# A change to a kernel

A Trainium2 kernel in raw Bass. Each change is traced through the code before it is run; then its result is given, and at the end why.

## The inputs

The reference program's inputs, by name, type and shape:

~~~text
L0_attn_x: float32 [4, 512, 128]
L0_attn_Wq: float32 [128, 128]
L0_attn_Wk: float32 [128, 128]
L0_attn_Wv: float32 [128, 128]
L0_attn_Wg: float32 [128, 128]
L0_attn_Wgk1: float32 [128, 16]
L0_attn_Wgk2: float32 [16, 128]
L0_attn_bgk2: float32 [128]
L0_attn_gamma: float32 [128]
L0_attn_beta: float32 [128]
L0_attn_Wout: float32 [128, 128]
L0_ffn_w1_w: float32 [512, 128]
L0_ffn_w1_s: float32 [512]
L0_ffn_w2_w: float32 [512, 128]
L0_ffn_w2_s: float32 [512]
L0_ffn_h1_w: float32 [512, 512]
L0_ffn_h1_s: float32 [512]
L0_ffn_h2_w: float32 [512, 512]
L0_ffn_h2_s: float32 [512]
L0_ffn_w3_w: float32 [128, 512]
L0_ffn_w3_s: float32 [128]
~~~

## The kernel

This version passes the check below. Parts that the changes do not touch are left out, as marked.

~~~python
from contextlib import ExitStack
import concourse.bass as bass
from concourse import mybir
P = 128
F32 = mybir.dt.float32
F32R = mybir.dt.float32r
ALU = mybir.AluOpType
ACT = mybir.ActivationFunctionType
EPS = 1e-5
GATE_SCALE = 1.0 / 16.0
SILU_SET, GELU_SET = "silu_and_others", "gelu_and_others"
def gla_ffn_kernel(nc, x, xT0, proj, gk1T, gk2, bias, cols, Wout, w12T, hT, w3T, out):
    B, L, HID = x.shape
    RANK = gk1T.shape[0]
    D_HID = w12T.shape[2]
    HEADS = 16
    DH = HID // HEADS
    TILES = L // P
    OB = D_HID // P
    assert HID == P and L == 512 and DH == 8 and OB == 4
    with ExitStack() as ctx:
        def sb(name, shape, dt=F32):
            return ctx.enter_context(nc.sbuf_tensor(name, shape, dt))
        def sem(name):
            return ctx.enter_context(nc.semaphore(name))
        def arena(name, nbytes, *tensors):
            base = -(-nc.sbuf_base // 32) * 32
            slab = sb(name, [P, nbytes // 4])
            return [nc.alloc_sbuf_tensor_at(n, shape, dt, offset=base + off) for n, shape, dt, off in tensors]
        ROW = L * 4
        x_hi, x_lo, f1_hi, f1_lo = arena(
            "place_f1", 2 * B * ROW, ("x_hi", [P, B, L], F32R, 0), ("x_lo", [P, B, L], F32R, B * ROW),
            ("f1_hi", [P, OB, L], F32R, 0), ("f1_lo", [P, OB, L], F32R, OB * ROW))
# ... lines 34 to 42 stand in the diff
        proj_lo = sb("proj_lo", [P, 5, HID], F32R)
        wgk1T = sb("wgk1T", [RANK, HID])
        bias_row = sb("bias_row", [1, HID])
        bias_hi = sb("bias_hi", [1, HID], F32R)
        bias_lo = sb("bias_lo", [1, HID], F32R)
        wgk2 = sb("wgk2", [RANK, HID])
        wout = sb("wout", [P, HID])
        wout_beta = sb("wout_beta", [P, HID])
        VECS = 4 * OB + 3
        vec_cols = sb("vec_cols", [P, VECS])
        scales = vec_cols[:, 0:4 * OB].rearrange("p (n o) -> p n o", o=OB)
        w3_col, gamma_col, beta_col = (vec_cols[:, 4 * OB + n:4 * OB + n + 1] for n in range(3))
        w12_hi = sb("w12_hi", [P, 2, D_HID], F32R)
        w12_lo = sb("w12_lo", [P, 2, D_HID], F32R)
        h_hi = sb("h_hi", [P, 2, OB, D_HID], F32R)
        h_lo = sb("h_lo", [P, 2, OB, D_HID], F32R)
        w3_hi = sb("w3_hi", [P, OB, HID], F32R)
        w3_lo = sb("w3_lo", [P, OB, HID], F32R)
        ident = sb("ident", [P, P])
        center = sb("center", [P, P])
        lo_sums = sb("lo_sums", [P, 6])
        lo_any = sb("lo_any", [P, 6])
# ... lines 65 to 81 stand in the diff
        og = sb("og", [P, L])
        r_stats = sb("r_stats", [P, TILES, 6])
        r_mv = sb("r_mv", [P, TILES, 2])
        r_var = sb("r_var", [P, TILES])
# ... lines 86 to 90 left out
        ones_row, yT = arena("place_yT", ROW, ("ones_row", [1, L], F32R, 0), ("yT", [P, L], F32, 0))
        e_stats = sb("e_stats", [P, TILES, 6])
        e_mv = sb("e_mv", [P, TILES, 2])
        e_var = sb("e_var", [P, TILES])
        e_rstd = sb("e_rstd", [P, TILES])
        GATE = ctx.enter_context(nc.psum_tensor("gate_now", [P, L], F32))
        S = [ctx.enter_context(nc.psum_tensor(f"state{i}", [P, L], F32)) for i in range(2)]
# ... lines 98 to 105 stand in the diff
        kv_w_loaded = sem("kv_w_loaded")
        gk_loaded = sem("gk_loaded")
        bias_hi_ready = sem("bias_hi_ready")
        bias_lo_ready = sem("bias_lo_ready")
        qg_w_loaded = sem("qg_w_loaded")
        vecs_loaded = sem("vecs_loaded")
        wout_loaded = sem("wout_loaded")
        w12_loaded = sem("w12_loaded")
        h1_loaded = sem("h1_loaded")
        h2_loaded = sem("h2_loaded")
        w3_loaded = sem("w3_loaded")
        consts_zero = sem("consts_zero")
        consts_ready = sem("consts_ready")
        ones_row_ready = sem("ones_row_ready")
        proj_hi_ready = sem("proj_hi_ready")
        proj_lo_ready = sem("proj_lo_ready")
        gk12_ready = sem("gk12_ready")
        w12_hi_loaded = sem("w12_hi_loaded")
        h1_hi_loaded = sem("h1_hi_loaded")
        h2_hi_loaded = sem("h2_hi_loaded")
        w3_hi_loaded = sem("w3_hi_loaded")
# ... lines 127 to 135 left out
        x_hi_ready = sem("x_hi_ready")
        x_lo_ready = sem("x_lo_ready")
        k_ready = sem("k_ready")
        q_ready = sem("q_ready")
# ... lines 140 to 145 stand in the diff
        silu_g_ready = sem("silu_g_ready")
        z_abs_ready = sem("z_abs_ready")
        z_exp_ready = sem("z_exp_ready")
        z_ln_ready = sem("z_ln_ready")
        z_log_ready = sem("z_log_ready")
        gate_ready = sem("gate_ready")
        gate_placed = sem("gate_placed")
        u_ready = sem("u_ready")
        scanned = sem("scanned")
        y_ready = sem("y_ready")
        summed = sem("summed")
# ... lines 157 to 159 left out
        o_var_ready = sem("o_var_ready")
# ... lines 161 to 168 left out
        x2_ready = sem("x2_ready")
# ... lines 170 to 194 left out
        x_rows = x.rearrange("b (j p) c -> b p j c", p=P)
        out_rows = out.rearrange("b (j p) c -> b p j c", p=P)
        def tile(j):
            return slice(j * P, (j + 1) * P)
# ... lines 199 to 220 left out
        W3_BANK = F[2]
        def s_bank(k):
            return S[(k + 1) % 2]
# ... lines 224 to 235 stand in the diff
            sp.dma_start(xT0_raw[:], xT0).then_inc(xT0_loaded, 16)
            sp.dma_start(proj_raw[:, 0:2], proj[:, 0:2]).then_inc(kv_w_loaded, 16)
            sp.dma_start(wgk1T[:], gk1T).then_inc(gk_loaded, 16)
# ... lines 239 to 293 stand in the diff
            store_q(2)
            store_k(3)
            store_q(3)
# ... lines 297 to 309 left out
            for h in range(2):
                pair = slice(2 * h, 2 * h + 2)
                sp.wait_ge(out_ready, TILES * (B - 1) + 2 * (h + 1))
                sp.dma_start(out_rows[B - 1][:, pair], out_tok[:, B - 1, pair]).then_inc(out_stored, 16)
            sp.wait_ge(out_stored, 16 * (B + 1))
# ... lines 315 to 340 stand in the diff
                    pool.wait_ge(y_ready, DH * b + k + 1)
                    if k == 1:
                        if b >= 1:
                            pool.wait_ge(centered, b)
                        first = y[:, 0]
                    else:
                        pool.wait_ge(summed, (DH - 3) * b + k - 1)
                        first = o_acc[:]
                    nc.gpsimd.tensor_tensor(o_acc[:], first, y[:, k % 4], ALU.add).then_inc(summed, 1)
# ... lines 350 to 356 left out
            def e_rstd_of(b):
                rstd_of(b, e_var, e_var_ready, e_rstd, e_rstd_ready)
                pool.wait_ge(e_rstd_ready, b + 1)
                pool.wait_ge(e_minus_ready, b + 1)
                if b >= 1:
                    pool.wait_ge(out_ready, TILES * b)
                nc.gpsimd.tensor_tensor(e_shift[:], e_minus[:], e_rstd[:], ALU.mult).then_inc(e_shift_ready, 1)
            def rest(b, layer, o):
                if layer == 0:
                    pool.wait_ge(f1_hi_ready, OB * b + o + 1)
                    pool.wait_ge(f1_ready, OB * b + o + 1)
                else:
                    pool.wait_ge(gelu_ready, 2 * OB * b + OB * (layer - 1) + o + 1)
                hi, lo = hidden[layer]
                nc.gpsimd.tensor_tensor(lo[:, o], full_block(layer, o), hi[:, o].bitcast(F32),
                                        ALU.subtract).then_inc(pool_rested, 1)
            def weight_lo(n):
                raw, hi, lo, (raw_loaded, hi_loaded) = weight_groups[n]
# ... lines 375 to 398 stand in the diff
                outer_products(a, 2)
                rest(a - 1, 0, 0)
                rest(a - 1, 0, 1)
                rest(a - 1, 0, 2)
                sum_over_k(a, (1,))
                outer_products(a, 3)
                rest(a - 1, 1, 0)
# ... lines 406 to 416 stand in the diff
            for o in range(3):
                rest(B - 1, 0, o)
            rest(B - 1, 1, 0)
            rest(B - 1, 1, 1)
            e_rstd_of(B - 2)
            for h in range(2):
                pair = slice(2 * h, 2 * h + 2)
# ... lines 424 to 430 left out
                nc.gpsimd.tensor_tensor(e_shift[:, pair], e_minus[:, pair], e_rstd[:, pair],
                                        ALU.mult).then_inc(e_shift_ready, 1)
        @block.tensor
        def _(pe):
            def three_passes(ps, wh, wl, mh, ml, start=True, stop=True, before_lo=None):
# ... lines 436 to 439 left out
                return nc.tensor.matmul(ps, wh, ml, start=False, stop=stop)
            def transpose_x(b):
                pe.wait_ge(x_loaded[b], 16)
# ... lines 443 to 448 stand in the diff
            def project_z(b):
                pe.wait_ge(proj_lo_ready, 2)
                pe.wait_ge(x_lo_ready, b + 1)
                pe.wait_ge(bias_hi_ready, 1)
                pe.wait_ge(ones_row_ready, 1)
# ... lines 454 to 457 left out
                three_passes(bank, proj_hi[:, 4], proj_lo[:, 4], x_hi[:, b], x_lo[:, b],
                             start=False).then_inc(z_ready, 1)
            def project_k(b):
                project(b, 0, K_BANK[b], k_ready)
# ... lines 462 to 468 stand in the diff
                if b >= 2:
                    pe.wait_ge(e_sum_ready, b - 1)
                pe.wait_ge(y_ready, DH * b + 7)
                nc.tensor.matmul(T[:], center[:], y[:, 2], start=True, stop=False)
                pe.wait_ge(y_ready, DH * b + 8)
                nc.tensor.matmul(T[:], center[:], y[:, 3], start=False, stop=False)
                pe.wait_ge(summed, (DH - 3) * (b + 1))
                nc.tensor.matmul(T[:], center[:], o_acc[:], start=False, stop=True).then_inc(centered, 1)
            def variance_o(b):
                pe.wait_ge(sq_ready, b + 1)
                for j in range(TILES):
                    last = nc.tensor.matmul(S[1][:, j:j + 1], o_sq[:, tile(j)], ones[:], start=True, stop=True)
                last.then_inc(o_var_sum_ready, 1)
            def project_beta(b):
                pe.wait_ge(silu_g_ready, b + 1)
                pe.wait_ge(wout_beta_ready, 1)
                for j in range(TILES):
                    last = nc.tensor.matmul(G_BANK[b][:, tile(j)], silu_g[:, b, tile(j)], wout_beta[:],
                                            start=True, stop=True)
                last.then_inc(beta_part_ready, 1)
            def project_out(b):
                pe.wait_ge(gated, b + 1)
                for j in range(TILES):
                    last = nc.tensor.matmul(S[0][:, tile(j)], og[:, tile(j)], wout[:], start=True, stop=True)
# ... lines 493 to 620 left out
            def rows(with_lo):
# ... lines 622 to 625 left out
                for layer in (1, 2):
                    for o in range(OB):
                        ffn_hidden(B - 1, layer, o, with_lo)
# ... lines 629 to 683 stand in the diff
            pe.wait_ge(exact_ready, 1)
            exact = pe.value_load(exact_flag[0:1, 0:1], min_val=0, max_val=1)
# ... lines 686 to 690 left out
        def _(act):
            def round_x(b):
                if b == 0:
                    act.wait_ge(xT0_loaded, 16)
                    nc.scalar.copy(x_hi[:, 0], xT0_raw[:]).then_inc(x_hi_ready, 1)
                else:
# ... lines 697 to 714 stand in the diff
                    act.wait_ge(z_log_ready, b - 1)
                z = z_a[:, b % 2]
                nc.scalar.activation(z, Z_BANK[b][:], ACT.Abs).then_inc(z_abs_ready, 1)
                act.wait_ge(z_abs_ready, b + 1)
                nc.scalar.activation(z, z, ACT.Exp, scale=-1.0).then_inc(z_exp_ready, 1)
                act.wait_ge(z_exp_ready, b + 1)
# ... lines 721 to 733 stand in the diff
                if b >= 1:
                    act.wait_ge(o_var_sum_ready, b)
                nc.scalar.activation(o_sq[:], T[:], ACT.Square).then_inc(sq_ready, 1)
# ... lines 737 to 739 left out
            def fold_beta():
                act.wait_ge(wout_loaded, 16)
                act.wait_ge(vecs_loaded, 16)
                nc.scalar.activation(wout_beta[:], wout[:], ACT.Identity, scale=beta_col).then_inc(wout_beta_ready, 1)
# ... lines 744 to 773 left out
            def out_normalise(b):
                act.wait_ge(e_rstd_ready, b + 1)
                act.wait_ge(e_shift_ready, b + 1)
                for j in range(TILES):
                    nc.scalar.activation(out_tok[:, b, j], out_tok[:, b, j], ACT.Identity, scale=e_rstd[:, j:j + 1],
                                         bias=e_shift[:, j:j + 1]).then_inc(out_ready, 1)
            def sum_lo(n):
                scratch = full[:, 0:2].rearrange("p n t -> p (n t)")
                _, _, lo, _ = weight_groups[n]
                act.wait_ge(w_lo_ready, n + 1)
                if n >= 1:
                    act.wait_ge(lo_summed, n)
                nc.scalar.activation(scratch[:, 0:lo.shape[1]], lo.bitcast(F32), ACT.Abs,
                                     accum_out=lo_sums[:, n:n + 1]).then_inc(lo_summed, 1)
# ... lines 788 to 796 left out
            def step(a):
                f = a - 1
                ffn_gelu(f, 2, 0)
                if a + 1 < B:
# ... lines 801 to 812 stand in the diff
            round_x(0)
# ... lines 814 to 859 stand in the diff
            first_layer(0)
            for a in range(1, B):
# ... lines 862 to 870 left out
            for h in range(2):
                act.wait_ge(e_rstd_ready, B + h)
                act.wait_ge(e_shift_ready, B + h)
                for j in (2 * h, 2 * h + 1):
                    nc.scalar.activation(out_tok[:, last_row, j], out_tok[:, last_row, j], ACT.Identity,
                                         scale=e_rstd[:, j:j + 1], bias=e_shift[:, j:j + 1]).then_inc(out_ready, 1)
        @block.vector
        def _(dve):
            def rest_of_x(b):
                dve.wait_ge(x_hi_ready, b + 1)
                raw = xT0_raw if b == 0 else X_BANK[b]
                nc.vector.tensor_tensor(x_lo[:, b], raw[:], x_hi[:, b].bitcast(F32),
                                        ALU.subtract).then_inc(x_lo_ready, 1)
            def log_gate(b):
# ... lines 885 to 911 stand in the diff
                for j in range(TILES):
                    nc.vector.bn_stats(stats[:, j], bank[:, tile(j)]).then_inc(stats_ready, 1)
            def mean_and_variance(b, stats, stats_ready, mv, mv_ready, var, var_ready):
                dve.wait_ge(stats_ready, TILES * (b + 1))
                for j in range(TILES):
                    nc.vector.bn_aggr(mv[:, j], stats[:, j]).then_inc(mv_ready, 1)
                dve.wait_ge(mv_ready, TILES * (b + 1))
                nc.vector.tensor_scalar(var[:], mv[:, :, 1], EPS, 1.0, ALU.add, ALU.mult).then_inc(var_ready, 1)
# ... lines 920 to 923 left out
            def add_beta_part(b):
                dve.wait_ge(beta_part_ready, b + 1)
                dve.wait_ge(x_loaded[b], 16)
                row = x_tok[:, b].rearrange("p j c -> p (j c)")
                nc.vector.tensor_tensor(row, G_BANK[b][:], row, ALU.add).then_inc(beta_part_added, 1)
# ... lines 929 to 952 left out
            def rest_of_x2(b):
                dve.wait_ge(x2_hi_ready, b + 1)
                nc.vector.tensor_tensor(x2_lo[:], T[:], x2_hi[:].bitcast(F32), ALU.subtract).then_inc(x2_lo_ready, 1)
            def ffn_product(b, o):
                bank = F[(2 * o + 1) % 4]
                dve.wait_ge(b_ready, OB * b + o + 1)
                dve.wait_ge(silu_a_ready, OB * b + o + 1)
                nc.vector.scalar_tensor_tensor(full_block(0, o), bank[:], scales[:, 1, o:o + 1], full[:, o % SLOTS],
                                               ALU.mult, ALU.mult).then_inc(f1_ready, 1)
            def rest(b, layer, o):
                if (layer, o) in ON_POOL:
                    return
                if layer == 0:
                    dve.wait_ge(f1_hi_ready, OB * b + o + 1)
                else:
                    dve.wait_ge(gelu_ready, 2 * OB * b + OB * (layer - 1) + o + 1)
                hi, lo = hidden[layer]
                nc.vector.tensor_tensor(lo[:, o], full_block(layer, o), hi[:, o].bitcast(F32),
                                        ALU.subtract).then_inc(dve_rested, 1)
# ... lines 972 to 978 left out
            def e_mean_and_variance(b):
                mean_and_variance(b, e_stats, e_stats_ready, e_mv, e_mv_ready, e_var, e_var_ready)
                nc.vector.tensor_scalar(e_minus[:], e_mv[:, :, 0], -1.0, 1.0, ALU.mult,
                                        ALU.mult).then_inc(e_minus_ready, 1)
            def flag_exact():
                dve.wait_ge(lo_count_ready, 1)
                nc.vector.tensor_scalar(exact_flag[:], F[0][0:1, 0:1], 0.0, 1.0, ALU.is_equal,
                                        ALU.mult).then_inc(exact_ready, 1)
            def period(a):
                f = a - 1
                ffn_product(f, 0)
                ffn_product(f, 1)
# ... lines 991 to 998 stand in the diff
                read_out(a, 2)
                if f >= 1:
                    e_statistics(f - 1)
# ... lines 1002 to 1014 stand in the diff
                rest(f, 2, 0)
                rest(f, 2, 1)
# ... lines 1017 to 1027 left out
                if a + 1 < B:
                    read_out(a + 1, 0)
            rest_of_x(0)
            dve.wait_ge(proj_hi_ready, 1)
# ... lines 1032 to 1082 stand in the diff
            last_row = B - 1
            ffn_product(last_row, 0)
            ffn_product(last_row, 1)
# ... lines 1086 to 1094 left out
            for h in range(2):
                pair = slice(2 * h, 2 * h + 2)
# ... lines 1097 to 1111 left out
def laid_out(inputs):
    import numpy as np
    get = {k.split("_", 1)[1]: np.asarray(v) for k, v in inputs.items()}
    D_HID, HID = get["ffn_w1_w"].shape
    OB = D_HID // HID
    x = get["attn_x"]
    proj = np.stack([get[f"attn_{n}"] for n in ("Wk", "Wv", "Wq", "Wg")], axis=1)
    cols = [get[f"ffn_{n}"].reshape(OB, HID) for n in ("w1_s", "w2_s", "h1_s", "h2_s")]
    cols += [get[n].reshape(1, HID) for n in ("ffn_w3_s", "attn_gamma", "attn_beta")]
    hT = [get[f"ffn_{n}"].T.reshape(OB, HID, D_HID) for n in ("h1_w", "h2_w")]
# ... lines 1122 to 1140 left out
~~~

## The check

Each version is built for the chip and then run in the instruction-level simulator with its race detector on. The run must end, and the outputs must be finite and agree with the reference within bounds. A version can fail by a data race, a semaphore race, a deadlock, NaN or inf, wrong values, a read of memory that it has not written, or a refusal by the build. The simulator fills memory that was never written with NaN and refuses most reads of bytes that still belong to an earlier tile.

## Change 1, to the kernel above

~~~diff
--- before.py
+++ after.py
@@ -34,9 +34,15 @@
         h_raw, f2_hi, f2_lo = arena(
             "place_f2", 2 * OB * ROW, ("h_raw", [P, 2, OB, D_HID], F32, 0),
             ("f2_hi", [P, OB, L], F32R, 0), ("f2_lo", [P, OB, L], F32R, OB * ROW))
-        w12_raw, w3_raw, xT0_raw, out_tok = arena(
+        w12_raw, w3_raw, out_tok = arena(
             "place_out", B * ROW, ("w12_raw", [P, 2, D_HID], F32, 0), ("w3_raw", [P, OB, HID], F32, 2 * ROW),
-            ("xT0_raw", [P, L], F32, 3 * ROW), ("out_tok", [P, B, TILES, HID], F32, 0))
+            ("out_tok", [P, B, TILES, HID], F32, 0))
+        rep_f, xT0_raw, y = arena(
+            "place_y", 4 * ROW, ("rep_f", [P, DH, P], F32, 0), ("xT0_raw", [P, L], F32, 3 * ROW), ("y", [P, 4, L], F32, 0))
+        u_tok, k_rep = arena("place_k", DH * ROW, ("u_tok", [P, TILES, DH, P], F32, 0), ("k_rep", [P, DH, L], F32, 0))
+        kv_tok, rep, q_hi, q_lo, q_rep = arena(
+            "place_q", DH * ROW, ("kv_tok", [P, TILES, 2 * HID], F32, 0), ("rep", [P, DH, P], F32R, 2 * ROW),
+            ("q_hi", [P, L], F32R, 4 * ROW), ("q_lo", [P, L], F32R, 5 * ROW), ("q_rep", [P, DH, L], F32, 0))
         proj_raw, o_acc = arena("place_o", ROW, ("proj_raw", [P, 4, HID], F32, 0), ("o_acc", [P, L], F32, 0))
         x_tok = sb("x_tok", [P, B, TILES, HID])
         proj_hi = sb("proj_hi", [P, 5, HID], F32R)
@@ -65,17 +71,14 @@
         exact_flag = sb("exact_flag", [1, 1], mybir.dt.int32)
         ones = sb("ones", [P, 1])
         half_neg = sb("half_neg", [P, TILES])
-        v_own = sb("v_own", [P, B, L])
+        v_own = sb("v_own", [P, B - 1, L])
         kq_own = sb("kq_own", [P, 4, L])
-        k_rep = sb("k_rep", [P, DH, L])
-        q_rep = sb("q_rep", [P, DH, L])
-        k_rows, q_rows = (nc.dram_tensor(n, [B, HEADS, DH * L], F32).ap() for n in ("k_rows", "q_rows"))
+        k_rows, q_rows = (nc.dram_tensor(n, [B - 1, HEADS, DH * L], F32).ap() for n in ("k_rows", "q_rows"))
         silu_g = sb("silu_g", [P, B, L])
         z_a, x2_hi, x2_lo = arena(
             "place_x2", 2 * ROW, ("z_a", [P, 2, L], F32, 0), ("x2_hi", [P, L], F32R, 0), ("x2_lo", [P, L], F32R, ROW))
         gate = sb("gate", [P, B, L])
         u = sb("u", [P, 4, L])
-        y = sb("y", [P, 4, L])
         o_sq = sb("o_sq", [P, L])
         o_var = sb("o_var", [P, TILES])
         o_rstd = sb("o_rstd", [P, TILES])
@@ -98,8 +101,8 @@
         T = ctx.enter_context(nc.psum_tensor("att", [P, L], F32))
         F = [ctx.enter_context(nc.psum_tensor(f"ffn{i}", [P, L], F32)) for i in range(4)]
         x_loaded = [sem(f"x_loaded{b}") for b in range(B)]
-        k_stored = [sem(f"k_stored{b}") for b in range(B)]
-        q_stored = [sem(f"q_stored{b}") for b in range(B)]
+        k_stored = [sem(f"k_stored{b}") for b in range(1, B)]
+        q_stored = [sem(f"q_stored{b}") for b in range(1, B)]
         k_rep_loaded = [sem(f"k_rep_loaded{n}") for n in range(4)]
         q_rep_loaded = [sem(f"q_rep_loaded{n}") for n in range(4)]
         xT0_loaded = sem("xT0_loaded")
@@ -140,6 +143,15 @@
         v_ready = sem("v_ready")
         z_ready = sem("z_ready")
         g_ready = sem("g_ready")
+        rep_ready = sem("rep_ready")
+        kv_ready = sem("kv_ready")
+        kv_copied = sem("kv_copied")
+        q0_ready = sem("q0_ready")
+        q_hi_ready = sem("q_hi_ready")
+        q_lo_ready = sem("q_lo_ready")
+        u_tok_ready = sem("u_tok_ready")
+        uT_ready = sem("uT_ready")
+        q_rep_ready = sem("q_rep_ready")
         k_kept = sem("k_kept")
         q_kept = sem("q_kept")
         v_kept = sem("v_kept")
@@ -224,12 +236,15 @@
         HALVES = (slice(0, L // 2), slice(L // 2, L))
         LAST_W3 = (F[2], F[3])
         LAST_Y = (T, S[0])
-        X_BANK = (None, F[2], F[3], T)
-        K_BANK = (S[0], F[1], F[1], F[1])
-        V_BANK = (F[0], F[2], F[2], F[2])
-        Q_BANK = (F[1], T, F[3], F[3])
-        Z_BANK = (S[1], F[0], F[3], F[0])
+        X_BANK = (None, F[0], F[1], F[2])
+        Z_BANK = (S[1], F[3], F[0], F[1])
+        KV0_BANKS, Q0_BANK = (T, S[0]), GATE
+        Q0_REP, U0 = (GATE, T), S
+        K_BANK = (None, F[2], F[1], F[1])
+        V_BANK = (None, F[3], F[2], F[2])
+        Q_BANK = (None, F[0], F[3], F[3])
         G_BANK = (F[0], F[1], F[2], F[3])
+        U_ON_DVE = (2, 3)
         block = ctx.enter_context(nc.Block())
         @block.sync
         def _(sp):
@@ -239,55 +254,52 @@
             sp.dma_start(wgk2[:], gk2).then_inc(gk_loaded, 16)
             sp.dma_start(bias_row[:], bias).then_inc(gk_loaded, 16)
             sp.dma_start(proj_raw[:, 2:4], proj[:, 2:4]).then_inc(qg_w_loaded, 16)
-            for b in range(1, B):
+            sp.dma_start(x_tok[:, 1], x_rows[1]).then_inc(x_loaded[1], 16)
+            sp.dma_start(w12_raw[:], w12T).then_inc(w12_loaded, 16)
+            for b in range(2, B):
                 sp.dma_start(x_tok[:, b], x_rows[b]).then_inc(x_loaded[b], 16)
-            sp.dma_start(w12_raw[:], w12T).then_inc(w12_loaded, 16)
             sp.dma_start(h_raw[:, 0], hT[:, 0]).then_inc(h1_loaded, 16)
+            sp.dma_start(vec_cols[:], cols).then_inc(vecs_loaded, 16)
+            sp.dma_start(wout[:], Wout).then_inc(wout_loaded, 16)
+            sp.dma_start(h_raw[:, 1], hT[:, 1]).then_inc(h2_loaded, 16)
+            sp.dma_start(w3_raw[:], w3T).then_inc(w3_loaded, 16)
+            sp.dma_start(x_tok[:, 0], x_rows[0]).then_inc(x_loaded[0], 16)
             def store_k(b):
-                sp.wait_ge(k_kept, b + 1)
-                sp.dma_start(k_rows[b].rearrange("h (k t) -> (h k) t", t=L), kq_own[:, 2 * (b % 2)]).then_inc(k_stored[b], 16)
+                sp.wait_ge(k_kept, b)
+                sp.dma_start(k_rows[b - 1].rearrange("h (k t) -> (h k) t", t=L),
+                             kq_own[:, 2 * (b % 2)]).then_inc(k_stored[b - 1], 16)
             def store_q(b):
-                sp.wait_ge(q_kept, b + 1)
-                sp.dma_start(q_rows[b].rearrange("h (k t) -> (h k) t", t=L), kq_own[:, 2 * (b % 2) + 1]).then_inc(q_stored[b], 16)
+                sp.wait_ge(q_kept, b)
+                sp.dma_start(q_rows[b - 1].rearrange("h (k t) -> (h k) t", t=L),
+                             kq_own[:, 2 * (b % 2) + 1]).then_inc(q_stored[b - 1], 16)
             def spread(dst, rows, n, loaded):
                 heads = rows[:, 2 * n * L:2 * (n + 1) * L].unsqueeze(1).to_broadcast([HEADS, DH, 2 * L])
                 sp.dma_start(dst[:, 2 * n:2 * n + 2].rearrange("p k t -> p (k t)"), heads).then_inc(loaded, 16)
             def load_k(b, n):
-                sp.wait_ge(k_stored[b], 16)
-                if b >= 1:
-                    sp.wait_ge(u_ready, 4 * (b - 1) + n + 1)
-                spread(k_rep, k_rows[b], n, k_rep_loaded[n])
+                sp.wait_ge(k_stored[b - 1], 16)
+                if b == 1:
+                    sp.wait_ge(uT_ready, DH)
+                else:
+                    sp.wait_ge(u_ready, 4 * (b - 2) + n + 1)
+                spread(k_rep, k_rows[b - 1], n, k_rep_loaded[n])
             def load_q(b, n):
-                sp.wait_ge(q_stored[b], 16)
-                if b >= 1:
+                sp.wait_ge(q_stored[b - 1], 16)
+                if b == 1:
+                    sp.wait_ge(q_rep_ready, DH)
+                else:
                     sp.wait_ge(y_ready, DH * (b - 1) + 2 * n + 2)
-                spread(q_rep, q_rows[b], n, q_rep_loaded[n])
+                spread(q_rep, q_rows[b - 1], n, q_rep_loaded[n])
             def store_out(b):
                 sp.wait_ge(out_ready, TILES * (b + 1))
                 sp.dma_start(out_rows[b], out_tok[:, b]).then_inc(out_stored, 16)
-            store_k(0)
-            load_k(0, 0)
-            load_k(0, 1)
-            store_q(0)
-            load_q(0, 0)
-            load_k(0, 2)
-            load_q(0, 1)
-            load_k(0, 3)
-            sp.dma_start(h_raw[:, 1], hT[:, 1]).then_inc(h2_loaded, 16)
-            load_q(0, 2)
-            load_q(0, 3)
-            sp.dma_start(vec_cols[:], cols).then_inc(vecs_loaded, 16)
-            sp.dma_start(wout[:], Wout).then_inc(wout_loaded, 16)
-            sp.dma_start(w3_raw[:], w3T).then_inc(w3_loaded, 16)
-            sp.dma_start(x_tok[:, 0], x_rows[0]).then_inc(x_loaded[0], 16)
             store_k(1)
+            store_q(1)
             load_k(1, 0)
             load_k(1, 1)
-            store_q(1)
             load_q(1, 0)
             load_k(1, 2)
+            load_k(1, 3)
             load_q(1, 1)
-            load_k(1, 3)
             load_q(1, 2)
             load_q(1, 3)
             store_k(2)
@@ -315,26 +327,45 @@
         @block.gpsimd
         def _(pool):
             nc.gpsimd.memset(ident[:], 0.0).then_inc(consts_zero, 1)
-            nc.gpsimd.memset(ones_row[:].bitcast(F32), 1.0).then_inc(ones_row_ready, 1)
+            nc.gpsimd.memset(rep_f[:], 0.0).then_inc(consts_zero, 1)
             nc.gpsimd.memset(center[:], -1.0 / P).then_inc(consts_zero, 1)
-            pool.dma_start(w12_hi[:], w12T).then_inc(w12_hi_loaded, 16)
             pool.wait_ge(consts_zero, 1)
             nc.gpsimd.affine_select(out=ident[:], in_=ident[:], compare_op=ALU.not_equal, fill=1.0, base=0,
                                     pattern=[[-1, P]], channel_multiplier=1).then_inc(consts_ready, 1)
+            nc.gpsimd.memset(ones_row[:].bitcast(F32), 1.0).then_inc(ones_row_ready, 1)
+            pool.wait_ge(consts_zero, 2)
+            rep_v = rep_f[:].rearrange("p k (h v) -> p k h v", v=DH)
+            nc.gpsimd.affine_select(out=rep_v, in_=rep_v, compare_op=ALU.not_equal, fill=1.0, base=0,
+                                    pattern=[[-1, DH], [-DH, HEADS], [0, DH]],
+                                    channel_multiplier=1).then_inc(consts_ready, 1)
             nc.gpsimd.memset(half_neg[:], -0.5).then_inc(consts_ready, 1)
             nc.gpsimd.memset(ones[:], 1.0).then_inc(consts_ready, 1)
-            pool.wait_ge(consts_zero, 2)
+            pool.wait_ge(consts_zero, 3)
             nc.gpsimd.affine_select(out=center[:], in_=center[:], compare_op=ALU.not_equal, fill=1.0 - 1.0 / P, base=0,
                                     pattern=[[-1, P]], channel_multiplier=1).then_inc(consts_ready, 1)
+            pool.wait_ge(consts_ready, 5)
+            pool.dma_start(w12_hi[:], w12T).then_inc(w12_hi_loaded, 16)
             pool.dma_start(h_hi[:, 0], hT[:, 0]).then_inc(h1_hi_loaded, 16)
-            pool.wait_ge(consts_ready, 4)
+            pool.dma_start(h_hi[:, 1], hT[:, 1]).then_inc(h2_hi_loaded, 16)
+            pool.dma_start(w3_hi[:], w3T).then_inc(w3_hi_loaded, 16)
+            def token_outer_products(tiles):
+                for j in tiles:
+                    pool.wait_ge(kv_copied, j // 2 + 1)
+                    k_b = kv_tok[:, j, 0:HID].rearrange("p (h k) -> p k h", k=DH)
+                    v_b = kv_tok[:, j, HID:2 * HID].rearrange("p (h v) -> p h v", v=DH)
+                    nc.gpsimd.tensor_tensor(
+                        u_tok[:, j].rearrange("p k (h v) -> p k h v", v=DH),
+                        v_b.unsqueeze(1).to_broadcast([P, DH, HEADS, DH]),
+                        k_b.unsqueeze(3).to_broadcast([P, DH, HEADS, DH]), ALU.mult).then_inc(u_tok_ready, 1)
             def outer_products(b, n):
-                pool.wait_ge(k_rep_loaded[n], 16 * (b + 1))
-                pool.wait_ge(v_kept, b + 1)
-                if b >= 1 or n >= 2:
+                pool.wait_ge(k_rep_loaded[n], 16 * b)
+                pool.wait_ge(v_kept, b)
+                if b == 1 and n <= 1:
+                    pool.wait_ge(y_ready, 6 + 2 * n)
+                else:
                     pool.wait_ge(scanned, DH * b + 2 * n - 2)
-                slot = 2 * (n % 2)
-                nc.gpsimd.tensor_tensor(u[:, slot:slot + 2], v_own[:, b].unsqueeze(1).to_broadcast([P, 2, L]),
+                slot = 2 * ((n + 1) % 2)
+                nc.gpsimd.tensor_tensor(u[:, slot:slot + 2], v_own[:, b - 1].unsqueeze(1).to_broadcast([P, 2, L]),
                                         k_rep[:, 2 * n:2 * n + 2], ALU.mult).then_inc(u_ready, 1)
             def sum_over_k(b, ks):
                 for k in ks:
@@ -375,24 +406,19 @@
                 pool.wait_ge(raw_loaded, 16)
                 pool.wait_ge(hi_loaded, 16)
                 nc.gpsimd.tensor_tensor(lo, raw, hi.bitcast(F32), ALU.subtract).then_inc(w_lo_ready, 1)
+            token_outer_products((0, 1))
             weight_lo(0)
-            outer_products(0, 0)
-            outer_products(0, 1)
-            pool.dma_start(h_hi[:, 1], hT[:, 1]).then_inc(h2_hi_loaded, 16)
-            pool.dma_start(w3_hi[:], w3T).then_inc(w3_hi_loaded, 16)
             weight_lo(1)
-            outer_products(0, 2)
             sum_over_k(0, (1,))
-            outer_products(0, 3)
+            weight_lo(2)
             sum_over_k(0, (2,))
-            weight_lo(2)
+            weight_lo(3)
             sum_over_k(0, (3,))
-            weight_lo(3)
+            weight_lo(4)
             sum_over_k(0, (4, 5))
+            weight_lo(5)
             outer_products(1, 0)
-            weight_lo(4)
             o_rstd_of(0)
-            weight_lo(5)
             r_rstd_of(0)
             outer_products(1, 1)
             for a in range(1, B):
@@ -406,11 +432,11 @@
                 sum_over_k(a, (2,))
                 rest(a - 1, 1, 1)
                 sum_over_k(a, (3, 4, 5))
+                if a >= 2:
+                    e_rstd_of(a - 2)
                 if a + 1 < B:
                     outer_products(a + 1, 0)
                 o_rstd_of(a)
-                if a >= 2:
-                    e_rstd_of(a - 2)
                 r_rstd_of(a)
                 if a + 1 < B:
                     outer_products(a + 1, 1)
@@ -443,6 +469,39 @@
                 for j in range(TILES):
                     last = nc.tensor.transpose(X_BANK[b][:, tile(j)], x_tok[:, b, j, :], ident[:])
                 last.then_inc(xT_ready, 1)
+            def project_kv0():
+                pe.wait_ge(x_hi_ready, 1)
+                pe.wait_ge(x_lo_ready, 1)
+                pe.wait_ge(proj_lo_ready, 1)
+                kv_h = proj_hi[:, 0:2, :].rearrange("p n c -> p (n c)")
+                kv_l = proj_lo[:, 0:2, :].rearrange("p n c -> p (n c)")
+                for pair in range(2):
+                    for half in range(2):
+                        t = tile(2 * pair + half)
+                        ps = KV0_BANKS[pair][:, half * 2 * HID:(half + 1) * 2 * HID]
+                        nc.tensor.matmul(ps, x_hi[:, 0, t], kv_h, start=True, stop=False)
+                        nc.tensor.matmul(ps, x_hi[:, 0, t], kv_l, start=False, stop=False)
+                        last = nc.tensor.matmul(ps, x_lo[:, 0, t], kv_h, start=False, stop=True)
+                    last.then_inc(kv_ready, 1)
+            def replicate_q0(k):
+                if k == 0:
+                    pe.wait_ge(q_lo_ready, 1)
+                elif k == 1:
+                    pe.wait_ge(kv_copied, 1)
+                else:
+                    pe.wait_ge(y_ready, k - 1)
+                nc.tensor.matmul(Q0_REP[k % 2][:], rep[:, k], q_hi[:], start=True, stop=False)
+                nc.tensor.matmul(Q0_REP[k % 2][:], rep[:, k], q_lo[:], start=False, stop=True).then_inc(q_rep_ready, 1)
+            def transpose_u0(k):
+                if k == 0:
+                    pe.wait_ge(u_tok_ready, TILES)
+                elif k == 1:
+                    pe.wait_ge(z_log_ready, 1)
+                else:
+                    pe.wait_ge(scanned, k - 1)
+                for j in range(TILES):
+                    last = nc.tensor.transpose(U0[k % 2][:, tile(j)], u_tok[:, j, k], ident[:])
+                last.then_inc(uT_ready, 1)
             def project(b, n, bank, ready):
                 pe.wait_ge(x_lo_ready, b + 1)
                 three_passes(bank[:], proj_hi[:, n], proj_lo[:, n], x_hi[:, b], x_lo[:, b]).then_inc(ready, 1)
@@ -462,7 +521,7 @@
             def project_v(b):
                 project(b, 1, V_BANK[b], v_ready)
             def project_q(b):
-                project(b, 2, Q_BANK[b], q_ready)
+                project(b, 2, Q0_BANK if b == 0 else Q_BANK[b], q0_ready if b == 0 else q_ready)
             def project_g(b):
                 project(b, 3, G_BANK[b], g_ready)
             def center_o(b):
@@ -629,55 +688,67 @@
                         ffn_hidden_rest(B - 1, layer, o)
                 last_out(with_lo)
             pe.wait_ge(gk_loaded, 48)
-            nc.tensor.matmul(T[:, 0:P], wgk1T[:], wgk2[:], start=True, stop=True).then_inc(gk12_ready, 1)
-            pe.wait_ge(x_hi_ready, 1)
-            pe.wait_ge(proj_lo_ready, 1)
-            project_k(0)
+            nc.tensor.matmul(S[1][:, P:2 * P], wgk1T[:], wgk2[:], start=True, stop=True).then_inc(gk12_ready, 1)
+            project_kv0()
             project_z(0)
-            project_v(0)
             pe.wait_ge(proj_lo_ready, 3)
             project_q(0)
-            pe.wait_ge(consts_ready, 4)
+            pe.wait_ge(consts_ready, 5)
             transpose_x(1)
+            transpose_u0(0)
+            transpose_u0(1)
+            pe.wait_ge(rep_ready, 1)
+            replicate_q0(0)
+            replicate_q0(1)
             transpose_x(2)
+            project_z(1)
+            transpose_u0(2)
+            replicate_q0(2)
             transpose_x(3)
+            transpose_u0(3)
+            replicate_q0(3)
+            project_z(2)
+            transpose_u0(4)
+            replicate_q0(4)
+            pe.wait_ge(x_lo_ready, 3)
+            project_z(3)
+            transpose_u0(5)
+            replicate_q0(5)
+            pe.wait_ge(x_lo_ready, 4)
+            project_k(1)
+            pe.wait_ge(z_log_ready, 2)
+            project_v(1)
+            pe.wait_ge(z_log_ready, 3)
+            project_q(1)
+            transpose_u0(6)
+            replicate_q0(6)
+            pe.wait_ge(z_log_ready, 4)
+            project_k(2)
+            pe.wait_ge(k_kept, 1)
+            project_v(2)
+            transpose_u0(7)
+            replicate_q0(7)
             pe.wait_ge(v_kept, 1)
-            project_z(1)
+            project_q(2)
             pe.wait_ge(q_kept, 1)
-            project_k(1)
-            project_v(1)
-            pe.wait_ge(x_lo_ready, 3)
-            project_z(2)
-            pe.wait_ge(x_lo_ready, 4)
-            project_q(1)
-            pe.wait_ge(z_log_ready, 2)
-            project_z(3)
+            project_g(0)
             pe.wait_ge(k_kept, 2)
-            project_k(2)
+            project_k(3)
+            project_beta(0)
+            center_o(0)
             pe.wait_ge(v_kept, 2)
-            project_v(2)
-            pe.wait_ge(z_log_ready, 3)
-            project_q(2)
-            pe.wait_ge(z_log_ready, 4)
-            project_g(0)
-            pe.wait_ge(k_kept, 3)
-            project_k(3)
-            pe.wait_ge(v_kept, 3)
             project_v(3)
-            pe.wait_ge(q_kept, 3)
+            pe.wait_ge(q_kept, 2)
             project_q(3)
-            project_beta(0)
-            pe.wait_ge(k_kept, 4)
-            project_g(1)
-            pe.wait_ge(v_kept, 4)
-            project_g(2)
-            project_beta(1)
-            pe.wait_ge(q_kept, 2)
-            center_o(0)
-            pe.wait_ge(q_kept, 4)
-            project_g(3)
             variance_o(0)
             project_out(0)
+            pe.wait_ge(k_kept, 3)
+            project_g(1)
+            pe.wait_ge(v_kept, 3)
+            project_g(2)
+            pe.wait_ge(q_kept, 3)
+            project_g(3)
+            project_beta(1)
             project_beta(2)
             project_beta(3)
             count_lo()
@@ -697,18 +768,23 @@
                     act.wait_ge(xT_ready, b)
                     nc.scalar.copy(x_hi[:, b], X_BANK[b][:]).then_inc(x_hi_ready, 1)
             def keep_k(b):
-                act.wait_ge(k_ready, b + 1)
-                if b >= 2:
-                    act.wait_ge(k_stored[b - 2], 16)
+                act.wait_ge(k_ready, b)
+                if b >= 3:
+                    act.wait_ge(k_stored[b - 3], 16)
                 nc.scalar.copy(kq_own[:, 2 * (b % 2)], K_BANK[b][:]).then_inc(k_kept, 1)
             def keep_v(b):
-                act.wait_ge(v_ready, b + 1)
-                nc.scalar.copy(v_own[:, b], V_BANK[b][:]).then_inc(v_kept, 1)
+                act.wait_ge(v_ready, b)
+                nc.scalar.copy(v_own[:, b - 1], V_BANK[b][:]).then_inc(v_kept, 1)
             def keep_q(b):
-                act.wait_ge(q_ready, b + 1)
-                if b >= 2:
-                    act.wait_ge(q_stored[b - 2], 16)
+                act.wait_ge(q_ready, b)
+                if b >= 3:
+                    act.wait_ge(q_stored[b - 3], 16)
                 nc.scalar.copy(kq_own[:, 2 * (b % 2) + 1], Q_BANK[b][:]).then_inc(q_kept, 1)
+            def copy_kv0():
+                for pair in range(2):
+                    act.wait_ge(kv_ready, pair + 1)
+                    nc.scalar.copy(kv_tok[:, 2 * pair:2 * pair + 2, :].rearrange("p j c -> p (j c)"),
+                                   KV0_BANKS[pair][:]).then_inc(kv_copied, 1)
             def log_part(b):
                 act.wait_ge(z_ready, b + 1)
                 if b >= 2:
@@ -721,13 +797,13 @@
                 nc.scalar.activation(z, z, ACT.Ln, bias=1.0).then_inc(z_ln_ready, 1)
             def gates(b):
                 act.wait_ge(z_log_ready, b + 1)
-                if b == 0:
-                    nc.scalar.activation(GATE[:], gate[:, 0], ACT.Exp, scale=GATE_SCALE).then_inc(gate_placed, 1)
+                nc.scalar.activation(gate[:, b], gate[:, b], ACT.Exp, scale=GATE_SCALE).then_inc(gate_ready, 1)
+            def place_gate(b):
+                act.wait_ge(gate_ready, b + 1)
+                if b == 1:
+                    act.wait_ge(y_ready, 7)
                 else:
-                    nc.scalar.activation(gate[:, b], gate[:, b], ACT.Exp, scale=GATE_SCALE).then_inc(gate_ready, 1)
-            def place_gate(b):
-                act.wait_ge(gate_ready, b)
-                act.wait_ge(scanned, DH * b)
+                    act.wait_ge(scanned, DH * b)
                 nc.scalar.copy(GATE[:], gate[:, b]).then_inc(gate_placed, 1)
             def square_o(b):
                 act.wait_ge(centered, b + 1)
@@ -801,12 +877,12 @@
                     place_gate(a + 1)
                 ffn_gelu(f, 2, 1)
                 square_o(a)
+                if a >= 2:
+                    out_normalise(a - 2)
                 ffn_gelu(f, 2, 2)
                 ffn_gelu(f, 2, 3)
-                if a >= 2:
-                    out_normalise(a - 2)
+                nc.scalar.preload_act_table_set(SILU_SET)
                 round_x2(a)
-                nc.scalar.preload_act_table_set(SILU_SET)
                 scale_y(f)
                 first_layer(a)
             nc.scalar.preload_act_table_set("natural_log_exp_and_others")
@@ -814,46 +890,48 @@
             act.wait_ge(kv_w_loaded, 16)
             nc.scalar.copy(proj_hi[:, 0:2], proj_raw[:, 0:2]).then_inc(proj_hi_ready, 1)
             act.wait_ge(gk12_ready, 1)
-            nc.scalar.copy(proj_hi[:, 4], T[:, 0:P]).then_inc(proj_hi_ready, 1)
+            nc.scalar.copy(proj_hi[:, 4], S[1][:, P:2 * P]).then_inc(proj_hi_ready, 1)
             act.wait_ge(gk_loaded, 48)
             nc.scalar.copy(bias_hi[:], bias_row[:]).then_inc(bias_hi_ready, 1)
-            keep_k(0)
             act.wait_ge(qg_w_loaded, 16)
             nc.scalar.copy(proj_hi[:, 2:4], proj_raw[:, 2:4]).then_inc(proj_hi_ready, 1)
+            act.wait_ge(consts_ready, 5)
+            nc.scalar.copy(rep[:], rep_f[:]).then_inc(rep_ready, 1)
+            copy_kv0()
             log_part(0)
-            keep_v(0)
+            act.wait_ge(q0_ready, 1)
+            nc.scalar.copy(q_hi[:], Q0_BANK[:]).then_inc(q_hi_ready, 1)
+            round_x(1)
             gates(0)
-            keep_q(0)
-            round_x(1)
             round_x(2)
+            log_part(1)
             round_x(3)
+            gates(1)
             sum_lo(0)
-            log_part(1)
+            log_part(2)
+            log_part(3)
+            gates(2)
             keep_k(1)
             keep_v(1)
-            log_part(2)
             keep_q(1)
-            gates(1)
-            log_part(3)
+            gates(3)
             keep_k(2)
             keep_v(2)
-            gates(2)
             keep_q(2)
-            sum_lo(1)
-            gates(3)
             nc.scalar.preload_act_table_set(SILU_SET)
             silu_of_g(0)
             fold_beta()
             keep_k(3)
+            sum_lo(1)
+            place_gate(1)
+            square_o(0)
             keep_v(3)
             keep_q(3)
             sum_lo(2)
+            sum_lo(3)
             silu_of_g(1)
-            place_gate(1)
             silu_of_g(2)
-            square_o(0)
             silu_of_g(3)
-            sum_lo(3)
             sum_lo(4)
             sum_lo(5)
             round_x2(0)
@@ -885,27 +963,49 @@
                 dve.wait_ge(z_ln_ready, b + 1)
                 nc.vector.scalar_tensor_tensor(gate[:, b], Z_BANK[b][:], 0.0, z_a[:, b % 2], ALU.min,
                                                ALU.subtract).then_inc(z_log_ready, 1)
+            def token_outer_product(j):
+                dve.wait_ge(kv_copied, j // 2 + 1)
+                k_b = kv_tok[:, j, 0:HID].rearrange("p (h k) -> p k h", k=DH)
+                v_b = kv_tok[:, j, HID:2 * HID].rearrange("p (h v) -> p h v", v=DH)
+                nc.vector.tensor_tensor(
+                    u_tok[:, j].rearrange("p k (h v) -> p k h v", v=DH),
+                    v_b.unsqueeze(1).to_broadcast([P, DH, HEADS, DH]),
+                    k_b.unsqueeze(3).to_broadcast([P, DH, HEADS, DH]), ALU.mult).then_inc(u_tok_ready, 1)
+            def scan0(k):
+                dve.wait_ge(uT_ready, k + 1)
+                if k == 0:
+                    dve.wait_ge(gate_ready, 1)
+                if k >= 3:
+                    dve.wait_ge(y_ready, k - 2)
+                nc.vector.tensor_tensor_scan(u[:, k % 3], gate[:, 0], U0[k % 2][:], 0.0, ALU.mult,
+                                             ALU.add).then_inc(scanned, 1)
+            def read_out0(k):
+                dve.wait_ge(q_rep_ready, k + 1)
+                dve.wait_ge(scanned, k + 1)
+                if k >= 4:
+                    dve.wait_ge(summed, max(k - 4, 1))
+                nc.vector.tensor_tensor(y[:, k % 4], Q0_REP[k % 2][:], u[:, k % 3], ALU.mult).then_inc(y_ready, 1)
             def scan(b, k):
                 if k % 2 == 0:
-                    dve.wait_ge(u_ready, 4 * b + k // 2 + 1)
+                    dve.wait_ge(u_ready, 4 * (b - 1) + k // 2 + 1)
                 if k == 0:
-                    dve.wait_ge(gate_placed, b + 1)
-                    dve.wait_ge(*((o_var_ready, b) if b >= 1 else (z_log_ready, 1)))
+                    dve.wait_ge(gate_placed, b)
+                    dve.wait_ge(o_var_ready, b)
                 if k == 1:
-                    dve.wait_ge(*((x2_ready, TILES * b) if b >= 1 else (k_kept, 1)))
+                    dve.wait_ge(x2_ready, TILES * b)
                 if k >= 2:
                     dve.wait_ge(y_ready, DH * b + k - 1)
-                nc.vector.tensor_tensor_scan(s_bank(k)[:], GATE[:], u[:, k % 4], 0.0, ALU.mult,
+                nc.vector.tensor_tensor_scan(s_bank(k)[:], GATE[:], u[:, (k + 2) % 4], 0.0, ALU.mult,
                                              ALU.add).then_inc(scanned, 1)
             def read_out(b, k):
                 if k % 2 == 0:
-                    dve.wait_ge(q_rep_loaded[k // 2], 16 * (b + 1))
+                    dve.wait_ge(q_rep_loaded[k // 2], 16 * b)
                 dve.wait_ge(scanned, DH * b + k + 1)
                 if k >= 4:
                     dve.wait_ge(summed, (DH - 3) * b + max(k - 4, 1))
-                elif k <= 1 and b >= 1:
+                elif k <= 1:
                     dve.wait_ge(summed, (DH - 3) * (b - 1) + 4 + k)
-                elif b >= 1:
+                else:
                     dve.wait_ge(centered, b)
                 nc.vector.tensor_tensor(y[:, k % 4], s_bank(k)[:], q_rep[:, k], ALU.mult).then_inc(y_ready, 1)
             def token_stats(stats, stats_ready, bank):
@@ -991,8 +1091,8 @@
                 if f >= 1:
                     add_x2(f - 1)
                 ffn_product(f, 2)
+                ffn_product(f, 3)
                 scan(a, 2)
-                ffn_product(f, 3)
                 read_out(a, 1)
                 rest(f, 0, 3)
                 scan(a, 3)
@@ -1002,13 +1102,13 @@
                 scan(a, 4)
                 read_out(a, 3)
                 scan(a, 5)
+                rest(f, 1, 2)
                 read_out(a, 4)
-                rest(f, 1, 2)
                 if f >= 1:
                     e_mean_and_variance(f - 1)
                 scan(a, 6)
+                rest(f, 1, 3)
                 read_out(a, 5)
-                rest(f, 1, 3)
                 scan(a, 7)
                 read_out(a, 6)
                 read_out(a, 7)
@@ -1032,51 +1132,55 @@
             nc.vector.tensor_tensor(proj_lo[:, 0:2], proj_raw[:, 0:2], proj_hi[:, 0:2].bitcast(F32),
                                     ALU.subtract).then_inc(proj_lo_ready, 1)
             dve.wait_ge(proj_hi_ready, 2)
-            nc.vector.tensor_tensor(proj_lo[:, 4], T[:, 0:P], proj_hi[:, 4].bitcast(F32),
+            nc.vector.tensor_tensor(proj_lo[:, 4], S[1][:, P:2 * P], proj_hi[:, 4].bitcast(F32),
                                     ALU.subtract).then_inc(proj_lo_ready, 1)
             dve.wait_ge(bias_hi_ready, 1)
             nc.vector.tensor_tensor(bias_lo[:], bias_row[:], bias_hi[:].bitcast(F32),
                                     ALU.subtract).then_inc(bias_lo_ready, 1)
+            token_outer_product(U_ON_DVE[0])
             dve.wait_ge(proj_hi_ready, 3)
             nc.vector.tensor_tensor(proj_lo[:, 2:4], proj_raw[:, 2:4], proj_hi[:, 2:4].bitcast(F32),
                                     ALU.subtract).then_inc(proj_lo_ready, 1)
+            token_outer_product(U_ON_DVE[1])
             log_gate(0)
+            dve.wait_ge(q_hi_ready, 1)
+            nc.vector.tensor_tensor(q_lo[:], Q0_BANK[:], q_hi[:].bitcast(F32), ALU.subtract).then_inc(q_lo_ready, 1)
             rest_of_x(1)
+            scan0(0)
+            scan0(1)
+            read_out0(0)
             rest_of_x(2)
+            read_out0(1)
+            scan0(2)
             rest_of_x(3)
-            scan(0, 0)
-            scan(0, 1)
-            read_out(0, 0)
+            scan0(3)
+            read_out0(2)
             log_gate(1)
-            scan(0, 2)
-            read_out(0, 1)
-            scan(0, 3)
-            read_out(0, 2)
+            scan0(4)
+            read_out0(3)
+            scan0(5)
+            read_out0(4)
             log_gate(2)
-            scan(0, 4)
-            read_out(0, 3)
-            scan(0, 5)
-            read_out(0, 4)
+            scan0(6)
+            read_out0(5)
             log_gate(3)
-            scan(0, 6)
-            read_out(0, 5)
-            scan(0, 7)
-            read_out(0, 6)
-            read_out(0, 7)
+            scan0(7)
+            read_out0(6)
+            read_out0(7)
             add_beta_part(0)
             apply_gate(0)
             o_variance(0)
             scan(1, 0)
             add_x(0)
-            add_beta_part(1)
             dve.wait_ge(lo_summed, WG)
             nc.vector.tensor_scalar(lo_any[:], lo_sums[:], 0.0, 1.0, ALU.not_equal, ALU.mult).then_inc(lo_any_ready, 1)
             x2_normalise(0)
+            add_beta_part(1)
             flag_exact()
-            scan(1, 1)
-            rest_of_x2(0)
             add_beta_part(2)
             add_beta_part(3)
+            rest_of_x2(0)
+            scan(1, 1)
             read_out(1, 0)
             for a in range(1, B):
                 period(a)
~~~

### Trace

1. Hunks in order, with B = 4 and ROW = 2048 bytes.
 - Arenas: `xT0_raw` and `rep_f` join `y` in place_y, `u_tok` joins `k_rep` in place_k, and `kv_tok`, `rep`, `q_hi`, `q_lo` join `q_rep` in place_q.
 - `v_own` and the DRAM rows lose row 0.
 - `k_stored` and `q_stored` shift by one. Nine semaphores are added.
 - Bank maps: KV0 in T and S[0], Q0 in GATE, `Q0_REP, U0 = (GATE, T), S`. X, Z, K, V and Q move within F, except that X3 and Q1 move from T into F.
 - SP: new load order, row 0 is no longer spread, new waits in `load_k` and `load_q`.
 - Pool: `rep_f` is built, five `consts_ready`, token outer products, new `u` slots, `e_rstd_of` moved.
 - PE: `project_kv0`, `replicate_q0`, `transpose_u0`, and a reordered prologue.
 - ACT: `copy_kv0`, `gates`, `place_gate`, `out_normalise` and a new prologue order.
 - DVE: `token_outer_product`, `scan0`, `read_out0`, and shifted counts in `scan` and `read_out`.

2. Do the arenas fit and hand over cleanly? place_y is 8192 bytes: `rep_f` 0–4095, `xT0_raw` 6144–8191. `y[:, 0]` is first written by `read_out0(0)`, which waits `q_rep_ready` 1. That follows `rep_ready`, so the copy out of `rep_f` is done. `y[:, 3]` is written by DVE after `scan0(3)`. `xT0_raw` was read by ACT before `x_hi_ready` 1 and by DVE before `x_lo_ready` 1, which leads through PE to `scanned`. place_k is 16384 bytes for both names, and `load_k(1, n)` waits `uT_ready` 8. place_q: `kv_tok` 0–4095, `rep` to 8191, `q_hi` to 10239, `q_lo` to 12287. `load_q(1, n)` waits `q_rep_ready` 8, which follows `u_tok_ready` 4 on PE. All closed. Total space shrinks by the lost `v_own` row.

3. Is `rep` right? The pattern gives p − k − 8h, so the fill 1.0 lands where p = 8h + k. Then `rep[:, k]` as stationary copies row 8h+k to every (h, v). `u_tok[t, k, (h v)]` = v[t, h, v]·k[t, h, k], and transposing it gives the layout of the old product. Each operand has three free dims. `consts_zero` reaches 3 and `consts_ready` 5, and the waits match. Values agree.

4. Is `u_tok_ready` ambiguous? Pool adds 2 (tiles 0, 1) and DVE adds 2 (tiles 2, 3). The only wait is for 4, which needs all of them. Tiles 2 and 3 wait `kv_copied` 2, so S[0] is free for `transpose_u0(0)`. `transpose_u0(1)` into S[1] waits `z_log_ready` 1, the last read of Z_BANK[0]. For k ≥ 2 it waits `scanned` k−1, the end of `scan0(k-2)`: k = 7 waits 6. Closed.

5. The gk product sits in S[1][:, 128:256]. `project_z(0)` waits `proj_lo_ready` 2, after both ACT and DVE have read it.

6. F banks.
 - X1 = F[0], then Z2 after `x_lo_ready` 3.
 - X2 = F[1], then Z3 after 4.
 - X3 = F[2], then K1 after 4.
 - Z1 = F[3], then V1 after `z_log_ready` 2.
 - Q1 in F[0] follows `z_log_ready` 3, and K2 in F[1] follows 4.
 - V2 in F[2] follows `k_kept` 1, and Q2 in F[3] follows `v_kept` 1.
 - G0 in F[0] follows `q_kept` 1, and K3 in F[1] follows `k_kept` 2.
 Each writer waits for its last reader.

7. `u` slots: `scan0(k)` writes u[k%3] after `y_ready` k−2, the end of `read_out0(k-3)`. `outer_products(1, 0)` writes u[2:4] after `y_ready` 6. The last user of u[2] is `read_out0(5)`, increment 6. `outer_products(1, 1)` writes u[0:2] after 8. `scan(1, k)` reads u[(k+2)%4], so k = 0 reads u[2]. Consistent. `y` slots: `read_out0(4)` waits `summed` 1, (6) waits 2 and (7) waits 3, as the ring needs.

8. GATE: Q0 is written, `q_hi` is read by ACT, `q_lo` by DVE, and then `replicate_q0(0)` follows `q_lo_ready`. Even k use GATE and the last is k = 6. `place_gate(1)` waits `y_ready` 7, which is increment number 7, from `read_out0(6)`. That closes GATE.

9. T: `replicate_q0(1)` follows `kv_copied` 1. Odd k use T: 1, 3, 5, 7, and `replicate_q0(7)` waits `y_ready` 6. The last reader is `read_out0(7)`: `nc.vector.tensor_tensor(y[:, k % 4], Q0_REP[k % 2][:], u[:, k % 3], ...)` with `Q0_REP[1]` = T. Its completion takes `y_ready` to 8. What writes T next? `center_o(0)`: `pe.wait_ge(y_ready, DH * b + 7)`, then `nc.tensor.matmul(T[:], center[:], y[:, 2], start=True, stop=False)`. With b = 0 the wait is for 7, satisfied by `read_out0(6)`. The wait for 8 stands only after that first write to T. For b = 0 the `e_sum_ready` wait is skipped.

10. Does any earlier PE wait imply `read_out0(7)` is done? Between `replicate_q0(7)` and `center_o(0)` the waits are `v_kept` 1, `q_kept` 1, `k_kept` 2, and those inside `project_q(2)`, `project_g(0)`, `project_k(3)` and `project_beta(0)`: `x_lo_ready`, `silu_g_ready` 1, `wout_beta_ready` 1. On ACT, everything up to `fold_beta()` waits on z, k, v, q and g projections, the gk product, `xT_ready`, `consts_ready` 5, loads, `z_log_ready` up to 4, `w_lo_ready` 1 and ACT's own `z_abs_ready` and `z_exp_ready`. The latest DVE event there is `log_gate(3)`, issued before `scan0(7)`, `read_out0(6)` and `read_out0(7)`. ACT first waits on `y_ready` in `place_gate(1)`, after the copies PE needs. So nothing orders `read_out0(7)` reading T before the `start=True` matmul into T. Earlier versions read the state banks in S, and T was not a source of `read_out`, so the count 7 sufficed for `y[:, 2]` alone.

11. Is the overlap real as well as unordered? `read_out0(6)` and `read_out0(7)` are adjacent on DVE, and the second can start as the first signals 7. PE, if already waiting, writes T then. All 128 partitions of one bank are read by VectorE and written by TensorE. The Trainium skill's PSUM page says two engines on one bank and quadrant are not arbitrated: a collision error is raised and readers mostly get wrong data.

12. Remaining places. Deadlock: `center_o(0)` precedes `project_v(3)` on PE, and `square_o(0)` precedes `keep_v(3)` on ACT, so no cycle. `add_beta_part(1)` needs `project_beta(1)`, which PE issues after `project_out(0)`, and `add_x(0)` precedes it. `scan(1, 0)` waits `gate_placed` 1 and `o_var_ready` 1. No cycle shows. The moved `e_rstd_of(a - 2)` keeps its own waits.

13. Weighing: one fault stands, the write to T in `center_o(0)` against the read in `read_out0(7)`. It is missing from the order on every schedule, so the race detector should report it, ahead of any value comparison. The forecast is a data race on PSUM bank T.

Verdict before the run: it fails with a data race (chance of passing: 4 in 100).

### Result

The version failed with a data race.

~~~text
PsumBankConflict: PSUM bank conflict (core 0): PE WRITE(att) and the earlier DVE READ(att) both use PSUM bank 3, partitions 0-31, and nothing orders them: the earlier instruction is DVE instruction #31 and engine PE is only synchronized with DVE instructions through #30.
Prior Instruction I-3044 : DVE TensorTensor wait:S[summed]>=3 out=[dt.float32@y_61_set+1536:[[2048, 128], [1, 512]]] in=[dt.float32@att_set:[[512, 128], [1, 512]], dt.float32@u_set+512:[[2048, 128], [1, 512]]] op=AluOpType.mult  update:S[y_ready]++1
Current Instruction I-633 :  PE Matmult wait:S[y_ready]>=7 out=[dt.float32@att_set:[[512, 128], [1, 512]]] in=[dt.float32@y_61_set+1024:[[2048, 128], [1, 512]], dt.float32@center_set:[[128, 128], [1, 128]]] start_tensor_calc=True stop_tensor_calc=False tile_size=(128, 128) tile_position=(0, 0) 
~~~

## Trying a fix

Step 9 found this fault, with step 10 ruling out other ordering: Matmult I-633 in `center_o(0)` waits for `y_ready` 7, while DVE TensorTensor #31, `read_out0(7)`, still reads `att` (T) in bank 3; PE knows DVE only through #30.

~~~diff
--- before.py
+++ after.py
@@ -528,5 +528,5 @@
                 if b >= 2:
                     pe.wait_ge(e_sum_ready, b - 1)
-                pe.wait_ge(y_ready, DH * b + 7)
+                pe.wait_ge(y_ready, DH * b + (8 if b == 0 else 7))
                 nc.tensor.matmul(T[:], center[:], y[:, 2], start=True, stop=False)
                 pe.wait_ge(y_ready, DH * b + 8)
~~~

For row 0 the first matmul into T now follows increment 8, the end of the last read of `Q0_REP[1]`; later rows read S and keep 7. `read_out0(7)` needs `summed` 3 and its own scan and replica, none of which waits for `centered`, so no cycle arises. The other bank handovers recount as closed. The main risk is a second fault in later periods or left-out lines that the first one hid. Chance of passing: 85 in 100.

The patched version passed the check.

The pass confirms that waiting for 8 on row 0 closes the conflict and that no second fault was hidden in the simulated run; the patched version was not run on a chip. This is a cure. It gives up only the chance for row 0's first centering matmul to run beside `read_out0(7)`. Moving the existing `pe.wait_ge(y_ready, DH * b + 8)` above that matmul would also serve, but would put an order on later rows that they do not need.

## Why change 1 failed

The rule comes from the message: two engines that use the same partitions of one PSUM bank need an order, even where the writer's own operands are ready. Before the change `read_out` took `s_bank(k)`, so no read-out touched T, and the wait for 7 only had to cover `y[:, 2]`. On a chip the bank collision needs the two accesses to overlap. PE issues `project_q(2)`, `project_g(0)`, `project_k(3)` and `project_beta(0)` between `replicate_q0(7)` and `center_o(0)`, and `read_out0(7)` also waits for `summed` 3 from Pool, so the code leaves open how often they would overlap; it was not run on a chip.

The trace in hindsight. Step 9 decided the case by following T to its last reader and then to its next writer. Step 10 completed it by checking that no PE wait or ACT copy in between orders the two.

The pass of the patched version, whose only difference is this wait, bears out under the simulator that the handovers in steps 2 to 8 and the absence of deadlock in step 12 hold. It settles nothing about the chip.

To carry over. When a change makes an existing instruction's PSUM bank the source of a new read, check that the bank's next writer is ordered after that read, by the read's own increment or by another chain of waits, since the writer's old wait may cover only its input operand.
